# A change to a kernel

A Trainium2 kernel in raw Bass. Each change is traced through the code before it is run; then its result is given, and at the end why.

## The inputs

From the reference program:

~~~python
kernel_name = 'mk_conv_seq_d1_conv_nchw256_4bc06a'
_drawn_inputs = setup_inputs
def setup_inputs(seed: int = 0):
    np.random.seed(seed)
    _w = jnp.asarray
    def _rec_inputs():
        import jax
        import jax.numpy as jnp
        _gk = jax.random.key(seed)
        x = 7.22e-05 + 1 * jax.random.normal(jax.random.fold_in(_gk, 1), (32, 256, 32, 32), jnp.float32)
        return x
    x = _rec_inputs()
    def _L0_conv_setup():
        import jax, jax.numpy as jnp
        import numpy as np
        T_FRAME = 8
        BN_EPS = 1e-05
        def _conv1x1(x_flat, w, b):
            return jnp.einsum('oc,ncp->nop', w, x_flat) + b[None, :, None]
        key = jax.random.key(seed)
        ks = jax.random.split(key, 9)
        N, C, H, W = (32, 256, 32, 32)
        scale = 1.0 / np.sqrt(C)
        return {'x': jax.random.normal(ks[0], (N, C, H, W), dtype=jnp.float32), 'w1': jax.random.normal(ks[1], (C, C), dtype=jnp.float32) * scale, 'b1': jax.random.normal(ks[2], (C,), dtype=jnp.float32) * 0.01, 'w2': jax.random.normal(ks[3], (C, C), dtype=jnp.float32) * scale, 'b2': jax.random.normal(ks[4], (C,), dtype=jnp.float32) * 0.01, 'w0': jax.random.normal(ks[5], (C, C), dtype=jnp.float32) * scale, 'b0': jax.random.normal(ks[6], (C,), dtype=jnp.float32) * 0.01, 'gamma': jax.random.normal(ks[7], (C,), dtype=jnp.float32) * 0.1 + 1.0, 'beta': jax.random.normal(ks[8], (C,), dtype=jnp.float32) * 0.01}
    _L0_conv_all = _L0_conv_setup()
    _L0_conv_in = {k: v for k, v in _L0_conv_all.items() if k in ('w1', 'b1', 'w2', 'b2', 'w0', 'b0', 'gamma', 'beta', )}
    del _L0_conv_all
    return {
        "x": x,
        "L0_conv_w1": _L0_conv_in["w1"],
        "L0_conv_b1": _L0_conv_in["b1"],
        "L0_conv_w2": _L0_conv_in["w2"],
        "L0_conv_b2": _L0_conv_in["b2"],
        "L0_conv_w0": _L0_conv_in["w0"],
        "L0_conv_b0": _L0_conv_in["b0"],
        "L0_conv_gamma": _L0_conv_in["gamma"],
        "L0_conv_beta": _L0_conv_in["beta"],
    }
def setup_inputs(seed=0):
    import zlib
    import numpy as np
    out = dict(_drawn_inputs(seed))
    spreads = {}
    factors = {'L0_conv_b1': 8.0, 'L0_conv_b2': 8.0, 'L0_conv_b0': 8.0, 'L0_conv_beta': 8.0}
    for name, (base, spread) in spreads.items():
        noise = np.random.default_rng([zlib.crc32(name.encode()), seed]).standard_normal(out[name].shape)
        drawn = base * np.exp(spread * noise) if base else spread * noise
        out[name] = jnp.asarray(drawn.astype(out[name].dtype))
    for name, factor in factors.items():
        out[name] = (out[name] * factor).astype(out[name].dtype)
    return out
~~~

## The kernel

This version passes the check below.

~~~python
from contextlib import ExitStack
import numpy as np
import concourse.bass as bass
from concourse import mybir
from concourse.alu_op_type import AluOpType as ALU
ACT = mybir.ActivationFunctionType
F32 = mybir.dt.float32
F32R = mybir.dt.float32r
AX_X = mybir.AxisListType.X
P = 128
T = 8
SBUF_START = 16640
EPS = 1e-5
STEPS = T - 1
STRIPS = 8
SLOTS = STEPS * STRIPS
BLOCK = 32
CARRY = 4
LAG = 8
HEAD = 12
XRING = 3
STAGES = 2
N_STRIP = SLOTS
N_PAIR = SLOTS // 4
N_Z = 2 * STEPS
N_VAL = 4 * T
N_SPLIT = 2 * T
N_OUT = 4 * T
CARRIED = 16 * 16
def nth(v, per_video, index):
    return v * per_video + (index + 1)
def values_frame(k, last=False):
    step, strip = divmod(k, STRIPS)
    if k == SLOTS - 1:
        return None if last else T
    return step + 1 if strip == (STRIPS - 1 if step < 2 else 4) else None
def nth_by_two(v, per_video, index):
    assert per_video % 2 == 0 and index % 2 == 1
    return (v * (per_video // 2) + (index + 1) // 2) * 2
def units_of_slot(k):
    units = [("scores", k)]
    step, strip = divmod(k, STRIPS)
    if strip == STRIPS - 1:
        units += [("z", 2 * (step + 1) + m) for m in range(2)]
    frame = values_frame(k)
    if frame is not None:
        units += [("values", 4 * frame + j) for j in range(4)]
    return units
BUFFERS = 3
UNITS = [u for k in range(SLOTS) for u in units_of_slot(k)]
assert len(UNITS) % BUFFERS == 0
BUFFER = {u: n % BUFFERS for n, u in enumerate(UNITS)}
def before_in_buffer(unit):
    n = UNITS.index(unit) - BUFFERS
    kind, index = UNITS[n]
    return (kind, index) if n >= 0 else (kind, index - {"scores": N_STRIP, "z": N_Z, "values": N_VAL}[kind])
def out_quarter(k):
    step, eighth = divmod(k - LAG, STRIPS)
    return step, eighth // 4, eighth % 4 // 2, eighth % 2 == 1
def out_tiles(k):
    step, half, m, _ = out_quarter(k)
    if step == 0:
        return [(f, 4 * half + 2 * m + f) for f in range(2)]
    if step > 0:
        return [(step + 1, 4 * (step + 1) + 2 * half + m)]
    frame = step + 1 + STEPS
    return [(frame, 4 * frame + 2 * half + m - N_OUT)]
def conv_attention_norm(nc, x, w1, b1, w2, b2, w0, b0, gamma, beta, out):
    N, C, H, W = x.shape
    HW = H * W
    VIDEOS = N // T
    assert C == 2 * P and HW == STRIPS * P and N % T == 0
    SCALE = float(C) ** -0.5
    CW = C + 2
    HALF = HW // 2
    x_d = x.rearrange("n (c p) h w -> n p c (h w)", p=P)
    out_d = out.rearrange("n (c p) h w -> n p c (h w)", p=P)
    attended_d = nc.dram_tensor("attended", (N, P, 2, HW), F32, kind="Internal").ap()
    with ExitStack() as ctx:
        def sem(name):
            return ctx.enter_context(nc.semaphore(name))
        places = {}
        top = [SBUF_START]
        def sb(name, shape, dt, at=None):
            size = int(np.prod(shape[1:])) * 4
            places[name] = top[0] if at is None else at
            if at is None:
                top[0] += -(-size // 32) * 32
            return nc.alloc_sbuf_tensor_at(name, shape, dt, offset=places[name])
        def psum(name, shape):
            return ctx.enter_context(nc.psum_tensor(name, shape, F32))
        stats = sb("stats", [P, 2, 2 * N, 6], F32)
        gamma_c = sb("gamma_c", [P, 2], F32)
        beta_c = sb("beta_c", [P, 2], F32)
        weights_loaded = sem("weights_loaded")
        ident_zero = sem("ident_zero")
        ident_ready = sem("ident_ready")
        prep_mm = sem("prep_mm")
        prep_hi = sem("prep_hi")
        prep_ready = sem("prep_ready")
        x_loaded = sem("x_loaded")
        x_hi = sem("x_hi")
        x_split = sem("x_split")
        scores_done = sem("scores_done")
        max_done = sem("max_done")
        shift_done = sem("shift_done")
        exp_done = sem("exp_done")
        recip_done = sem("recip_done")
        probs_done = sem("probs_done")
        flipped = sem("flipped")
        carried = [sem(f"carried{i}") for i in range(2)]
        turned_hi = sem("turned_hi")
        turned_split = sem("turned_split")
        z_done = sem("z_done")
        z_hi = sem("z_hi")
        z_split = sem("z_split")
        values_done = sem("values_done")
        values_hi = sem("values_hi")
        values_split = sem("values_split")
        out_done = sem("out_done")
        out_copied = sem("out_copied")
        stats_done = sem("stats_done")
        out_stored = [sem(f"out_stored{i}") for i in range(STAGES)]
        xs = sb("xs", [P, XRING, 2, 2, HW], F32R)
        zs = sb("zs", [P, 2, 2, HW], F32R)
        vs = sb("vs", [P, 2, 2, STRIPS, C], F32R)
        ps = sb("ps", [P, 2, 2, HALF // BLOCK, STRIPS, BLOCK], F32R)
        Q = sb("Q", [P, 2, P // BLOCK, 2, STRIPS, BLOCK], F32)
        turned = sb("turned", [P, 2 * P // BLOCK, STRIPS, BLOCK], F32)
        probs = sb("probs", [P, HW], F32)
        stage = sb("stage", [P, STAGES, HALF], F32)
        mh = sb("mh", [P, 2, C], F32R)
        ml = sb("ml", [P, 2, C], F32R)
        wvh = sb("wvh", [P, 2, CW], F32R)
        wvl = sb("wvl", [P, 2, CW], F32R)
        r_bias = sb("r_bias", [P, 1], F32)
        b0_c = sb("b0_c", [P, 2], F32)
        u_c = sb("u_c", [P, 2], F32)
        b1_c = sb("b1_c", [P, 2], F32)
        b2_c = sb("b2_c", [P, 2], F32)
        ident = sb("ident", [P, P], F32)
        r_all = sb("r_all", [P, T, STRIPS], F32)
        negmax = sb("negmax", [P, 2], F32)
        shift = sb("shift", [P, 2], F32)
        total = sb("total", [P, 2], F32)
        inverse = sb("inverse", [P, 2], F32)
        xh, xl = xs[:, :, 0], xs[:, :, 1]
        zh, zl = zs[:, 0], zs[:, 1]
        vh, vl = vs[:, :, 0], vs[:, :, 1]
        ph, pl = ps[:, :, 0], ps[:, :, 1]
        sp = [psum(f"sp{i}", [P, 2, HALF]) for i in range(BUFFERS)]
        op = [psum(f"op{i}", [P, HALF]) for i in range(2)]
        FRAME = 2 * HW * 4
        homes = [("xs", 0), ("xs", 2), ("vs", 0), ("xs", 4), ("zs", 0), ("Q", 0), ("ps", 0), ("ps", 2)]
        RING = len(homes)
        ROUNDS = N // RING
        assert N % RING == 0
        pairs = [sb(f"pair{i}", [P, 2, 2, HW], F32, at=places[name] + k * FRAME) for i, (name, k) in enumerate(homes)]
        moments = sb("moments", [P, 2, 2], F32)
        varied = sb("varied", [P, 2], F32)
        root = sb("root", [P, 2], F32)
        guess = sb("guess", [P, 2], F32)
        error = sb("error", [P, 2], F32)
        gain = sb("gain", [P, 2], F32)
        offset = sb("offset", [P, 2], F32)
        chain = sem("chain")
        var_ready = sem("var_ready")
        root_ready = sem("root_ready")
        affine_ready = sem("affine_ready")
        pair_loaded = [sem(f"pair_loaded{i}") for i in range(RING)]
        pair_scaled = sem("pair_scaled")
        pair_summed = sem("pair_summed")
        pair_stored = [sem(f"pair_stored{i}") for i in range(RING)]
        w1_s, w2_s, w0_s = [sb(name, [P, 2, C], F32, at=places["Q"] + n * 2 * C * 4)
                            for n, name in enumerate(("w1_s", "w2_s", "w0_s"))]
        def strip_of(parts, k):
            blocks = parts.shape[1]
            first = k % 2 + (8 * (k // 2 % 2) if blocks == HALF // BLOCK else 0)
            return parts[:, first:first - k % 2 + 8:2].rearrange("p i j s -> p i (j s)")
        def arrival(k):
            return turned[:] if k // 2 % 2 == 0 else strips_landing[:, (k // 4) % 2]
        landing = sb("landing", [P, XRING, 2, 2, HW], F32, at=places["xs"])[:, :, 1]
        strips_landing = sb("strips_landing", list(ps.shape), F32, at=places["ps"])[:, :, 1]
        def span(a, b):
            return slice(a * P, b * P)
        with nc.Block() as block:
            @block.gpsimd
            def _(pool):
                nc.gpsimd.memset(ident[:], 0.0).then_inc(ident_zero, 1)
                pool.wait_ge(ident_zero, 1)
                nc.gpsimd.affine_select(out=ident[:], in_=ident[:], compare_op=ALU.not_equal, fill=1.0,
                                        base=0, pattern=[[-1, P]], channel_multiplier=1).then_inc(ident_ready, 1)
                def turned_lo_of(v, k):
                    half = (k // 4) % 2
                    pool.wait_ge(turned_hi, nth(v, N_STRIP, k))
                    nc.gpsimd.tensor_tensor(strip_of(pl[:, half], k), strip_of(arrival(k), k),
                                            strip_of(ph[:, half].bitcast(F32), k), ALU.subtract
                                            ).then_inc(turned_split, 1)
                for k in range(CARRY, HEAD):
                    turned_lo_of(0, k - CARRY)
                with pool.Fori(0, VIDEOS - 1) as v:
                    for k in range(HEAD, SLOTS):
                        turned_lo_of(v, k - CARRY)
                    for k in range(HEAD):
                        turned_lo_of(v + 1, k - CARRY)
                for k in range(HEAD, SLOTS + CARRY):
                    turned_lo_of(VIDEOS - 1, k - CARRY)
            @block.sync
            def _(sp_):
                for dst, src in ((w1_s, w1), (w2_s, w2), (w0_s, w0)):
                    sp_.dma_start(dst[:], src.rearrange("(t p) c -> p t c", p=P)).then_inc(weights_loaded, 16)
                with nc.allow_non_contiguous_dma(reason="five columns of 256 numbers"):
                    for dst, src in ((b1_c, b1), (b2_c, b2), (b0_c, b0), (gamma_c, gamma), (beta_c, beta)):
                        sp_.dma_start(dst[:], src.rearrange("(t p) -> p t", p=P)).then_inc(weights_loaded, 16)
                def load_x(v, frame):
                    sp_.dma_start(landing[:, frame % T % XRING], x_d[v * T + frame]).then_inc(x_loaded, 16)
                def carry(v, k):
                    sp_.wait_ge(flipped, nth(v, N_STRIP, k))
                    if k // 2 % 2 == 0 and not (isinstance(v, int) and nth(v, N_STRIP, k - 4) <= 0):
                        sp_.wait_ge(turned_split, nth_by_two(v, N_STRIP, k - 4))
                    to = arrival(k)
                    base = to.shape[1] - 2 * P // BLOCK if k // 2 % 2 else 0
                    for i in range(P // BLOCK):
                        for j in range(P // BLOCK):
                            sp_.dma_start(
                                to[BLOCK * j:BLOCK * (j + 1), base + 2 * i:base + 2 * i + 2],
                                Q[BLOCK * i:BLOCK * (i + 1), k // 2 % 2, j]).then_inc(carried[k // 2 % 2], 16)
                def load_pair(n, i):
                    sp_.dma_start(pairs[i][:, 0], attended_d[n]).then_inc(pair_loaded[i], 16)
                    sp_.dma_start(pairs[i][:, 1], x_d[n]).then_inc(pair_loaded[i], 16)
                def slot(v, k, first=False, last=False, tail=False):
                    step, strip = divmod(k, STRIPS)
                    if not tail:
                        if strip == 0:
                            sp_.wait_ge(z_done, nth(v, N_Z, 2 * step + 1))
                            load_x(v, step + 1)
                        if k % 4 == 1:
                            carry(v, k)
                    _, half, m, second = out_quarter(k)
                    if second and not (first and k < LAG):
                        for frame, tile in out_tiles(k):
                            n = v * T + (frame if tile >= 0 else frame - T)
                            sp_.wait_ge(out_copied, nth(v, N_OUT, tile))
                            sp_.dma_start(attended_d[n][:, m, half * HALF:(half + 1) * HALF],
                                          stage[:, tile % STAGES, :]).then_inc(out_stored[tile % STAGES], 16)
                    if k % 4 == 3 and not tail:
                        carry(v, k)
                    if k == SLOTS - 5 and not last and not tail:
                        sp_.wait_ge(x_hi, nth(v, N_SPLIT, 2 * 7))
                        load_x(v, T)
                for k in range(HEAD):
                    slot(0, k, first=True)
                with sp_.Fori(0, VIDEOS - 1) as v:
                    for k in range(HEAD, SLOTS):
                        slot(v, k)
                    for k in range(HEAD):
                        slot(v + 1, k)
                end = VIDEOS - 1
                left = {
                    STRIPS * 6: [(0, [(z_done, nth(end, N_Z, 2 * 6 + 1))])],
                    SLOTS - 3: [(1, [(values_done, nth(end, N_VAL, 4 * 7 + 3))])],
                    SLOTS: [(2, [(out_done, nth(end, N_OUT, 4 * 6 + 3))]),
                            (3, [(scores_done, VIDEOS * N_STRIP)]), (4, [])],
                    SLOTS + 3: [(5, [(c, VIDEOS * N_PAIR * CARRIED) for c in carried])],
                    SLOTS + 4: [(6, [(out_done, nth(end, N_OUT, 4 * 7 + 1))]), (7, [])],
                }
                for k in range(HEAD, SLOTS + LAG):
                    if k < SLOTS:
                        slot(end, k, last=True)
                    else:
                        slot(VIDEOS, k - SLOTS, tail=True)
                    if k == STRIPS * 6:
                        for s in out_stored:
                            sp_.wait_ge(s, 16 * end * N_OUT // STAGES)
                    for i, waits in left.get(k, []):
                        for done, count in waits:
                            sp_.wait_ge(done, count)
                        load_pair(i, i)
                for s in out_stored:
                    sp_.wait_ge(s, 16 * VIDEOS * N_OUT // STAGES)
                with sp_.Fori(1, ROUNDS) as g:
                    for i in range(RING):
                        sp_.wait_ge(pair_stored[i], 16 * g)
                        load_pair(g * RING + i, i)
            @block.tensor
            def _(pe):
                def product(outs, weights, movings, start=True, stop=True):
                    n = len(weights)
                    for c, (w_hi, w_lo) in enumerate(weights):
                        for w, part in ((w_hi, 0), (w_hi, 1), (w_lo, 0)):
                            for h, o in enumerate(outs):
                                mm = nc.tensor.matmul(o, w, movings[c][h][part],
                                                      start=start and c == 0 and part == 0 and w is w_hi,
                                                      stop=stop and c == n - 1 and w is w_lo)
                    return mm
                pe.wait_ge(weights_loaded, 16 * 8)
                pe.wait_ge(ident_ready, 1)
                for i in range(2):
                    for o in range(2):
                        nc.tensor.matmul(sp[0][:, i, 0:C], w1_s[:, o, span(i, i + 1)], w2_s[:, o, :],
                                         start=o == 0, stop=o == 1)
                for i in range(2):
                    for o in range(2):
                        nc.tensor.transpose(sp[1][:, i, span(o, o + 1)], w0_s[:, o, span(i, i + 1)], ident[:])
                for at, (w, b) in enumerate(((w2_s, b1_c), (w1_s, b2_c))):
                    for m in range(2):
                        for o in range(2):
                            nc.tensor.matmul(op[0][:, 2 * at + m:2 * at + m + 1], w[:, o, span(m, m + 1)],
                                             b[:, o:o + 1], start=o == 0, stop=o == 1)
                for o in range(2):
                    mm = nc.tensor.matmul(op[0][:, 4:5], b1_c[:, o:o + 1].to_broadcast([P, P]),
                                          b2_c[:, o:o + 1], start=o == 0, stop=o == 1)
                mm.then_inc(prep_mm, 1)
                def wait_buffer(v, unit):
                    kind, index = before_in_buffer(unit)
                    if kind == "scores":
                        if not (isinstance(v, int) and nth(v, N_STRIP, index) <= 0):
                            pe.wait_ge(exp_done, nth(v, N_STRIP, index))
                    elif kind == "z":
                        pe.wait_ge(z_split, nth(v, N_Z, index))
                    else:
                        pe.wait_ge(values_split, nth(v, N_VAL, index))
                def scores(v, k):
                    step, strip = divmod(k, STRIPS)
                    key = max(step - 1, 0) % XRING
                    wait_buffer(v, ("scores", k))
                    if strip == 0:
                        pe.wait_ge(z_split, nth(v, N_Z, 2 * step + 1))
                    a = span(strip, strip + 1)
                    halves = [slice(h * HALF, (h + 1) * HALF) for h in range(2)]
                    product([sp[BUFFER["scores", k]][:, h, :] for h in range(2)],
                            [(zh[:, c, a], zl[:, c, a]) for c in range(2)],
                            [[(xh[:, key, c, s], xl[:, key, c, s]) for s in halves] for c in range(2)]
                            ).then_inc(scores_done, 1)
                def make_z(v, frame):
                    for m in range(2):
                        index = 2 * frame + m
                        q = frame % STEPS % XRING
                        wait_buffer(v, ("z", index))
                        pe.wait_ge(x_split, nth(v, N_SPLIT, 2 * (frame if frame < STEPS else T) + 1))
                        halves = [slice(h * HALF, (h + 1) * HALF) for h in range(2)]
                        product([sp[BUFFER["z", index]][:, h, :] for h in range(2)],
                                [(mh[:, c, span(m, m + 1)], ml[:, c, span(m, m + 1)]) for c in range(2)],
                                [[(xh[:, q, c, s], xl[:, q, c, s]) for s in halves] for c in range(2)]
                                ).then_inc(z_done, 1)
                def make_values(v, frame):
                    q = frame % T % XRING
                    for j in range(4):
                        index = 4 * frame + j
                        wait_buffer(v, ("values", index))
                        pe.wait_ge(x_split, nth(v, N_SPLIT, 2 * frame + 1))
                        for i in range(2):
                            a = span(2 * j + i, 2 * j + i + 1)
                            mm = product([sp[BUFFER["values", index]][:, i, 0:CW]],
                                         [(xh[:, q, c, a], xl[:, q, c, a]) for c in range(2)],
                                         [[(wvh[:, c, :], wvl[:, c, :])] for c in range(2)])
                        mm.then_inc(values_done, 1)
                def attend(v, k):
                    step, half, m, second = out_quarter(k)
                    for frame, tile in out_tiles(k):
                        if not second:
                            if m == 0:
                                pe.wait_ge(turned_split, nth(v, N_STRIP, STRIPS * step + 4 * half + 3))
                                pe.wait_ge(values_split, nth(v, N_VAL, 4 * (step + 1) + 3 if step >= 0 else -1))
                            if not (isinstance(v, int) and nth(v, N_OUT, tile - 2) <= 0):
                                pe.wait_ge(out_copied, nth(v, N_OUT, tile - 2))
                        gs = range(4 * second, 4 * second + 4)
                        mm = product([op[tile % 2][:].rearrange("p (n s) -> p n s", s=BLOCK)],
                                     [(vh[:, frame % 2, g, span(m, m + 1)], vl[:, frame % 2, g, span(m, m + 1)])
                                      for g in gs],
                                     [[(ph[:, half, :, g, :], pl[:, half, :, g, :])] for g in gs],
                                     start=not second, stop=second)
                        if second:
                            mm.then_inc(out_done, 1)
                def slot(v, k, first=False, last=False):
                    step, strip = divmod(k, STRIPS)
                    scores(v, k)
                    if strip == STRIPS - 1 and not (last and step == STEPS - 1):
                        make_z(v, step + 1)
                    if not (first and k < LAG):
                        attend(v, k)
                    frame = values_frame(k, last)
                    if frame is not None:
                        make_values(v, frame)
                pe.wait_ge(prep_ready, 1)
                make_z(-1, STEPS)
                make_values(-1, T)
                for k in range(HEAD):
                    slot(0, k, first=True)
                with pe.Fori(0, VIDEOS - 1) as v:
                    for k in range(HEAD, SLOTS):
                        slot(v, k)
                    for k in range(HEAD):
                        slot(v + 1, k)
                for k in range(HEAD, SLOTS):
                    slot(VIDEOS - 1, k, last=True)
                for k in range(LAG):
                    attend(VIDEOS, k)
            @block.scalar
            def _(act):
                act.dma_start(landing[:, 0], x_d[0]).then_inc(x_loaded, 16)
                act.wait_ge(prep_mm, 1)
                nc.scalar.activation(mh[:], sp[0][:, :, 0:C], ACT.Copy, scale=SCALE).then_inc(prep_hi, 1)
                nc.scalar.activation(wvh[:, :, 0:C], sp[1][:, :, 0:C], ACT.Copy).then_inc(prep_hi, 1)
                def split_x(v, frame, c):
                    q = frame % T % XRING
                    act.wait_ge(x_loaded, 16 * nth(v, T, frame))
                    nc.scalar.activation(xh[:, q, c, :], landing[:, q, c, :], ACT.Copy).then_inc(x_hi, 1)
                def values_hi_of(v, frame):
                    for j in range(4):
                        act.wait_ge(values_done, nth(v, N_VAL, 4 * frame + j))
                        nc.scalar.activation(vh[:, frame % 2, 2 * j:2 * j + 2, :],
                                             sp[BUFFER["values", 4 * frame + j]][:, :, 0:C],
                                             ACT.Copy).then_inc(values_hi, 1)
                def z_hi_of(v, index):
                    for m in range(2):
                        act.wait_ge(z_done, nth(v, N_Z, index + m))
                        nc.scalar.activation(zh[:, m, :], sp[BUFFER["z", index + m]][:].rearrange("p a b -> p (a b)"),
                                             ACT.Identity, bias=u_c[:, m:m + 1]).then_inc(z_hi, 1)
                def turned_hi_of(v, k):
                    act.wait_ge(carried[k // 2 % 2], CARRIED * nth(v, N_PAIR, k // 4))
                    if k % 4 == 0 and not (isinstance(v, int) and v == 0 and k + CARRY - 1 < LAG):
                        act.wait_ge(out_done, nth(v, N_OUT, out_tiles(k + CARRY - 1)[-1][1]))
                    nc.scalar.activation(strip_of(ph[:, (k // 4) % 2], k), strip_of(arrival(k), k), ACT.Copy
                                         ).then_inc(turned_hi, 1)
                def copy_out(v, k):
                    _, _, m, second = out_quarter(k)
                    if second:
                        for _, tile in out_tiles(k):
                            act.wait_ge(out_done, nth(v, N_OUT, tile))
                            if not (isinstance(v, int) and nth(v, N_OUT, tile - STAGES) <= 0):
                                act.wait_ge(out_stored[tile % STAGES],
                                            16 * (v * (N_OUT // STAGES) + (tile - tile % STAGES) // STAGES))
                                act.wait_ge(stats_done, nth(v, N_OUT, tile - STAGES))
                            for r in range(2):
                                copy = nc.scalar.activation(
                                    stage[:, tile % STAGES, span(2 * r, 2 * r + 2)].rearrange(
                                        "p (k i s) -> p i k s", k=2, s=BLOCK),
                                    op[tile % 2][:, span(2 * r, 2 * r + 2)].rearrange(
                                        "p (i k s) -> p i k s", k=2, s=BLOCK),
                                    ACT.Identity, bias=b0_c[:, m:m + 1])
                            copy.then_inc(out_copied, 1)
                def slot(v, k, first=False, last=False):
                    step, strip = divmod(k, STRIPS)
                    act.wait_ge(shift_done, nth(v, N_STRIP, k))
                    if not (first and k < 1):
                        act.wait_ge(flipped, nth(v, N_STRIP, k - 1))
                    nc.scalar.activation(probs[:], sp[BUFFER["scores", k]][:].rearrange("p a b -> p (a b)"),
                                         ACT.Exp, bias=shift[:, k % 2:k % 2 + 1],
                                         accum_out=total[:, k % 2:k % 2 + 1]).then_inc(exp_done, 1)
                    if strip == STRIPS - 1 and not (last and step == STEPS - 1):
                        z_hi_of(v, 2 * (step + 1))
                    if not (first and k < CARRY):
                        turned_hi_of(v, k - CARRY)
                    if not (first and k < LAG):
                        copy_out(v, k)
                    frame = values_frame(k, last)
                    if frame is not None:
                        values_hi_of(v, frame)
                    if strip in (1, 2):
                        split_x(v, step + 1, strip - 1)
                    if k in (SLOTS - 3, SLOTS - 2) and not last:
                        split_x(v, T, k - (SLOTS - 3))
                for c in range(2):
                    split_x(0, 0, c)
                z_hi_of(-1, 2 * STEPS)
                values_hi_of(-1, T)
                for k in range(HEAD):
                    slot(0, k, first=True)
                with act.Fori(0, VIDEOS - 1) as v:
                    for k in range(HEAD, SLOTS):
                        slot(v, k)
                    for k in range(HEAD):
                        slot(v + 1, k)
                for k in range(HEAD, SLOTS):
                    slot(VIDEOS - 1, k, last=True)
                for k in range(LAG):
                    if k < CARRY:
                        turned_hi_of(VIDEOS, k - CARRY)
                    copy_out(VIDEOS, k)
                act.wait_ge(var_ready, 1)
                nc.scalar.activation(root[:], varied[:], ACT.Sqrt).then_inc(root_ready, 1)
                act.wait_ge(affine_ready, 1)
                def scale(n, i, g):
                    act.wait_ge(pair_loaded[i], 32 * (g + 1))
                    for c in range(2):
                        nc.scalar.activation(pairs[i][:, 0, c, :], pairs[i][:, 0, c, :], ACT.Identity,
                                             bias=offset[:, c:c + 1], scale=gain[:, c:c + 1]).then_inc(pair_scaled, 1)
                def store(n, i):
                    act.wait_ge(pair_summed, 2 * (n + 1))
                    act.dma_start(out_d[n], pairs[i][:, 0]).then_inc(pair_stored[i], 16)
                scale(0, 0, 0)
                for i in range(1, RING):
                    scale(i, i, 0)
                    store(i - 1, i - 1)
                with act.Fori(1, ROUNDS) as g:
                    for i in range(RING):
                        store(g * RING + i - 1, (i - 1) % RING)
                        scale(g * RING + i, i, g)
                store(N - 1, RING - 1)
                for i in range(RING):
                    act.wait_ge(pair_stored[i], 16 * ROUNDS)
            @block.vector
            def _(dve):
                nc.vector.memset(wvh[:, :, CW - 1:CW].bitcast(F32), 0.0)
                nc.vector.memset(wvl[:, :, CW - 1:CW].bitcast(F32), 0.0)
                dve.wait_ge(prep_mm, 1)
                nc.vector.tensor_scalar(u_c[:], op[0][:, 0:2], SCALE, None, ALU.mult)
                nc.vector.tensor_scalar(r_bias[:], op[0][:, 4:5], SCALE, None, ALU.mult)
                for j in range(2):
                    nc.vector.tensor_scalar(wvh[:, j, C:C + 1], op[0][:, 2 + j:3 + j], SCALE, None, ALU.mult
                                            ).then_inc(prep_hi, 1)
                dve.wait_ge(prep_hi, 4)
                for j in range(2):
                    nc.vector.scalar_tensor_tensor(out=wvl[:, j, C:C + 1], in0=op[0][:, 2 + j:3 + j], scalar=SCALE,
                                                   in1=wvh[:, j, C:C + 1].bitcast(F32), op0=ALU.mult, op1=ALU.subtract)
                nc.vector.scalar_tensor_tensor(out=ml[:], in0=sp[0][:, :, 0:C], scalar=SCALE, in1=mh[:].bitcast(F32),
                                               op0=ALU.mult, op1=ALU.subtract)
                nc.vector.tensor_tensor(wvl[:, :, 0:C], sp[1][:, :, 0:C], wvh[:, :, 0:C].bitcast(F32),
                                        ALU.subtract).then_inc(prep_ready, 1)
                def split_x(v, frame, c):
                    q = frame % T % XRING
                    dve.wait_ge(x_hi, nth(v, N_SPLIT, 2 * frame + c))
                    nc.vector.tensor_tensor(xl[:, q, c, :], landing[:, q, c, :], xh[:, q, c, :].bitcast(F32),
                                            ALU.subtract).then_inc(x_split, 1)
                def values_of(v, frame):
                    for j in range(4):
                        values = sp[BUFFER["values", 4 * frame + j]]
                        dve.wait_ge(values_hi, nth(v, N_VAL, 4 * frame + j))
                        nc.vector.tensor_scalar(r_all[:, frame % T, 2 * j:2 * j + 2], values[:, :, C], r_bias[:], None,
                                                ALU.add)
                        nc.vector.tensor_tensor(vl[:, frame % 2, 2 * j:2 * j + 2, :], values[:, :, 0:C],
                                                vh[:, frame % 2, 2 * j:2 * j + 2, :].bitcast(F32),
                                                ALU.subtract).then_inc(values_split, 1)
                def z_lo_of(v, index):
                    for m in range(2):
                        dve.wait_ge(z_hi, nth(v, N_Z, index + m))
                        nc.vector.scalar_tensor_tensor(
                            out=zl[:, m, :], in0=sp[BUFFER["z", index + m]][:].rearrange("p a b -> p (a b)"),
                            scalar=u_c[:, m:m + 1], in1=zh[:, m, :].bitcast(F32), op0=ALU.add,
                            op1=ALU.subtract).then_inc(z_split, 1)
                def statistics(v, k):
                    _, half, m, second = out_quarter(k)
                    if second:
                        for frame, tile in out_tiles(k):
                            n = (v * T + (frame if tile >= 0 else frame - T)) * 2 + half
                            dve.wait_ge(out_copied, nth(v, N_OUT, tile))
                            nc.vector.bn_stats(stats[:, m, n, :], stage[:, tile % STAGES, :]).then_inc(stats_done, 1)
                def slot(v, k, first=False, last=False):
                    step, strip = divmod(k, STRIPS)
                    two = slice(k % 2, k % 2 + 1)
                    r = r_all[:, step, strip:strip + 1]
                    dve.wait_ge(scores_done, nth(v, N_STRIP, k))
                    nc.vector.tensor_reduce(negmax[:, two], sp[BUFFER["scores", k]][:].rearrange("p a b -> p (a b)"),
                                            AX_X, ALU.max, negate=True).then_inc(max_done, 1)
                    if strip == 0:
                        dve.wait_ge(values_split, nth(v, N_VAL, 4 * step + 3))
                    dve.wait_ge(max_done, nth(v, N_STRIP, k))
                    nc.vector.scalar_tensor_tensor(out=shift[:, two], in0=negmax[:, two], scalar=r, in1=r,
                                                   op0=ALU.subtract, op1=ALU.add).then_inc(shift_done, 1)
                    dve.wait_ge(exp_done, nth(v, N_STRIP, k))
                    nc.vector.reciprocal(inverse[:, two], total[:, two]).then_inc(recip_done, 1)
                    dve.wait_ge(recip_done, nth(v, N_STRIP, k))
                    nc.vector.tensor_scalar(probs[:], probs[:], inverse[:, two], None, ALU.mult).then_inc(probs_done, 1)
                    dve.wait_ge(probs_done, nth(v, N_STRIP, k))
                    if not (isinstance(v, int) and nth(v, N_PAIR, k // 4 - 1) <= 0):
                        dve.wait_ge(carried[k // 2 % 2], CARRIED * nth(v, N_PAIR, k // 4 - 1))
                    nc.vector.transpose(Q[:, k // 2 % 2, :, k % 2].rearrange("p jj j s -> p j jj s"), probs[:]
                                        ).then_inc(flipped, 1)
                    if strip == STRIPS - 1 and not (last and step == STEPS - 1):
                        z_lo_of(v, 2 * (step + 1))
                    if not (first and k < LAG):
                        statistics(v, k)
                    frame = values_frame(k, last)
                    if frame is not None:
                        values_of(v, frame)
                    if strip in (1, 2):
                        split_x(v, step + 1, strip - 1)
                    if k in (SLOTS - 3, SLOTS - 2) and not last:
                        split_x(v, T, k - (SLOTS - 3))
                for c in range(2):
                    split_x(0, 0, c)
                z_lo_of(-1, 2 * STEPS)
                values_of(-1, T)
                for k in range(HEAD):
                    slot(0, k, first=True)
                with dve.Fori(0, VIDEOS - 1) as v:
                    for k in range(HEAD, SLOTS):
                        slot(v, k)
                    for k in range(HEAD):
                        slot(v + 1, k)
                for k in range(HEAD, SLOTS):
                    slot(VIDEOS - 1, k, last=True)
                for k in range(LAG):
                    statistics(VIDEOS, k)
                links = [0]
                def link(ins):
                    links[0] += 1
                    ins.then_inc(chain, 1)
                    dve.wait_ge(chain, links[0])
                dve.wait_ge(stats_done, VIDEOS * N_OUT)
                for c in range(2):
                    link(nc.vector.bn_aggr(moments[:, c, :], stats[:, c, :, :].rearrange("p n s -> p (n s)")))
                nc.vector.tensor_scalar(varied[:], moments[:, :, 1], EPS, None, ALU.add).then_inc(var_ready, 1)
                dve.wait_ge(root_ready, 1)
                link(nc.vector.reciprocal(guess[:], root[:]))
                for _ in range(2):
                    link(nc.vector.tensor_tensor(error[:], guess[:], guess[:], ALU.mult))
                    link(nc.vector.tensor_tensor(error[:], error[:], varied[:], ALU.mult))
                    link(nc.vector.tensor_scalar(error[:], error[:], -0.5, 1.5, ALU.mult, ALU.add))
                    link(nc.vector.tensor_tensor(guess[:], guess[:], error[:], ALU.mult))
                link(nc.vector.tensor_tensor(gain[:], guess[:], gamma_c[:], ALU.mult))
                link(nc.vector.tensor_tensor(error[:], gain[:], moments[:, :, 0], ALU.mult))
                nc.vector.tensor_tensor(offset[:], beta_c[:], error[:], ALU.subtract).then_inc(affine_ready, 1)
                with dve.Fori(0, ROUNDS) as g:
                    for i in range(RING):
                        for c in range(2):
                            dve.wait_ge(pair_scaled, 2 * (g * RING + i) + c + 1)
                            nc.vector.tensor_tensor(pairs[i][:, 0, c, :], pairs[i][:, 0, c, :], pairs[i][:, 1, c, :],
                                                    ALU.add).then_inc(pair_summed, 1)
_INS = ["x", "L0_conv_w1", "L0_conv_b1", "L0_conv_w2", "L0_conv_b2", "L0_conv_w0", "L0_conv_b0", "L0_conv_gamma",
        "L0_conv_beta"]
def kernel(**inputs):
    import numpy as _np
    import concourse.bacc as _bacc
    from concourse import mybir as _mybir
    from concourse.bass_utils import run_bass_kernel_spmd as _run
    nc = _bacc.Bacc("TRN2", target_bir_lowering=False, num_devices=1)
    arrays, args = {}, []
    for name in _INS:
        a = _np.ascontiguousarray(inputs[name])
        arrays[f"in_{name}_dram"] = a
        args.append(nc.dram_tensor(f"in_{name}_dram", a.shape, _mybir.dt.from_np(a.dtype), kind="ExternalInput").ap())
    y = nc.dram_tensor("out_0_dram", inputs["x"].shape, _mybir.dt.float32, kind="ExternalOutput").ap()
    conv_attention_norm(nc, *args, y)
    r = _run(nc, [arrays], core_ids=[0])
    return r.results[0]["out_0_dram"]
~~~

## The check

Each version is built for the chip and then run in the instruction-level simulator with its race detector on. The run must end, and the outputs must be finite and agree with the reference within bounds. A version can fail by a data race, a semaphore race, a deadlock, NaN or inf, wrong values, a read of memory that it has not written, or a refusal by the build. The simulator fills memory that was never written with NaN and refuses most reads of bytes that still belong to an earlier tile.

## Change 1, to the kernel above

~~~diff
--- before.py
+++ after.py
@@ -231,9 +231,6 @@
                 def slot(v, k, first=False, last=False, tail=False):
                     step, strip = divmod(k, STRIPS)
                     if not tail:
-                        if strip == 0:
-                            sp_.wait_ge(z_done, nth(v, N_Z, 2 * step + 1))
-                            load_x(v, step + 1)
                         if k % 4 == 1:
                             carry(v, k)
                     _, half, m, second = out_quarter(k)
@@ -243,11 +240,16 @@
                             sp_.wait_ge(out_copied, nth(v, N_OUT, tile))
                             sp_.dma_start(attended_d[n][:, m, half * HALF:(half + 1) * HALF],
                                           stage[:, tile % STAGES, :]).then_inc(out_stored[tile % STAGES], 16)
-                    if k % 4 == 3 and not tail:
-                        carry(v, k)
                     if k == SLOTS - 5 and not last and not tail:
                         sp_.wait_ge(x_hi, nth(v, N_SPLIT, 2 * 7))
                         load_x(v, T)
+                    if strip == STRIPS - 1 and not (last and step == STEPS - 1) and not tail:
+                        sp_.wait_ge(z_done, nth(v, N_Z, 2 * (step + 1) + 1))
+                        load_x(v, step + 2)
+                    if k % 4 == 3 and not tail:
+                        carry(v, k)
+                sp_.wait_ge(x_hi, 1)
+                load_x(0, 1)
                 for k in range(HEAD):
                     slot(0, k, first=True)
                 with sp_.Fori(0, VIDEOS - 1) as v:
~~~

### Trace

1. The diff by hunk.
   - Hunk 1 removes, at strip 0, the wait on `z_done` for z unit 2*step+1 and `load_x(v, step + 1)` (xs ring, `x_loaded`).
   - Hunk 2 moves `carry` at k % 4 == 3 below the stores and the `SLOTS - 5` load. It adds, at strip 7, a wait on `z_done` for unit 2*(step+1)+1 and `load_x(v, step + 2)`. Before the first slot it adds `sp_.wait_ge(x_hi, 1)` and `load_x(0, 1)`.

2. Prologue. Does `load_x(0, 1)` mix its increments with frame 0's on `x_loaded`? ScalarE issues frame 0's load and waits for 16 before the first `xh` write, whose completion makes `x_hi` 1. So frame 0 has landed before frame 1 is issued. The target is `landing[:, 1]`, disjoint from slot 0, while w1/w2/w0 sit in Q. Closed.

3. Step 0, k=7: the wait is nth(0,14,3)=4, then frame 2 goes to slot 2. Frame 1 has been split by then, since `make_z(v, 1)` waits for its `x_split`. Step 3, k=31: the wait is nth(0,14,9)=10, then frame 5 goes to slot 2. Scores of step 3 use key 2, also slot 2. TensorE issues scores(31) before z unit 9, and the Trainium skill's TensorE page states that matmuls start and complete in program order, so `z_done` 10 covers those reads. Values of frame 2 were made in step 1. Frame 4, in slot 1, is untouched. This middle trip is ordered.

4. Does the later `carry` close a cycle with the added wait? At k=7 and k=55, TensorE issues scores(k), then z, then attend (which it skips at k=7 of video 0). Z needs `x_split` and earlier buffer releases, none of which needs carry(k). SP's store at an odd eighth already waits for `out_copied`, which ScalarE gives after `z_hi_of` in the same slot, so `z_done` is met by then. The carries of k-2 and k-4 were issued earlier. No cycle appears.

5. Frame 8, k=51: `sp_.wait_ge(x_hi, nth(v, N_SPLIT, 2 * 7))` is 15 for v=0. Frame 7's load was issued at k=47 and is split at strips 1 and 2 of step 6, k=49 and 50. `load_x(v, T)` writes slot 8%8%3=0. Frame 6 held slot 0, and its values and z were made in step 5; scores of step 6 use key 5, slot 2. Ordered.

6. Last strip of a looped video, k=55, step 6, v=0. The guard `not (last and step == STEPS - 1)` is true because last is False. The wait is nth(0,14,15)=16, and the call is `load_x(v, 8)`. What did the removed line load after the same `z_done` count? At step 0 of v+1 it was frame 1, number 9, slot 1. The new line names frame 8 again, already loaded at k=51, and `frame % T % XRING` gives slot 0.

7. Who uses `landing[:, 0]`, the same bytes as `xl[:, 0]`, then? Frame 8 was split at k=53 and 54, so the bytes hold its low part. In TensorE's slot 55 the order is scores, `make_z(v, 7)`, attend, then `make_values(v, 8)`, with q=0 and `xl[:, q, c, a]` as an operand. Scores of the next video at step 0 (key 0) and step 1 (key 0) read `xl[:, 0]` too. The DMA waits only for z unit 15 and, ahead of it in the slot, for `out_copied`. Neither follows `make_values(v, 8)` or the next scores. Nor do those reads wait for this load: `make_values` waits for `x_split` nth(0,16,17)=18, met by the earlier split. Write and reads are unordered.

8. Counts: each looped video still issues eight increments of 16, frames 2 to 7 and frame 8 twice. For v=1, frame 1, ScalarE waits for 16*nth(1,8,1)=160, which the second load of frame 8 supplies. It then reads `landing[:, 1]`, holding video 0's frame 7 low part. Frame 1 of videos 1 to 3 is never loaded, so on a chip values would also be wrong later, with no hang.

9. Last video: step 5 loads frame 7 at k=47, and step 6 is excluded. The `left` loads keep their waits. Nothing new arises there.

10. Weighing: the DMA write into `xl[:, 0]` at k=55 of the first loop trip against TensorE's reads is unordered on every schedule and comes before any comparison of outputs. On a chip the stale frame 1 would give wrong values at the end. The forecast is a data race reported first.

Verdict before the run: it fails with a data race (chance of passing: 2 in 100).

### Result

The version failed with a data race.

~~~text
RaceCondition: Single-core race (core 0)
WRITE(landing_93) without proper synchronization with prior op READ(xs_52) which is PE instruction #1941, but this WRITE is only synchronized with PE instructions through #1938. The current op is SDMA packets on HWDGE queue of SP (qSPDynamicHW) engines 0,1,2,3,4,5,6,7,8,9,10,11,12,13,14,15 (#476 on engine 0).
Prior Instruction I-4452 :  PE Matmult out=[dt.float32@sp2_set:[[1024, 128], [1, 258]]] in=[dt.float32r@wvh_62_set:[[516, 128], [1, 258]], dt.float32r@xs_52_set+2048:[[12288, 128], [1, 128]]] start_tensor_calc=False stop_tensor_calc=False tile_size=(128, 128) tile_position=(0, 0) 
Current Instruction I-1294 :  SP DMACopy wait:S[z_done]>=R[SP_tmp_1291] out=[dt.float32@landing_93_set+2048:[[12288, 128], [1024, 2], [1, 1024]], R64[SP_bcreg0_lo:SP_bcreg0_hi]] in=[dt.float32@in_x_dram_set:R[SP_tmp_1229][[1024, 128], [131072, 2], [1, 1024]], R64[SP_bcreg0_lo:SP_bcreg0_hi]] queue=qSPDynamicHW mode=Copy oob_is_err=True cce_op=AluOpType.bypass single_packet=False ant_dge_precooked=True  update:S[x_loaded]+=16
~~~

## Trying a fix

Steps 6 and 7 found this: `load_x(v, step + 2)` at k=55 is the message's SP WRITE(landing_93), and `make_values(v, 8)` is the READ(xs_52) beside `wvh_62`. Step 6 must load frame T + 1 into slot 1, the next video's frame 1.

~~~diff
--- before.py
+++ after.py
@@ -246,5 +246,5 @@
                     if strip == STRIPS - 1 and not (last and step == STEPS - 1) and not tail:
                         sp_.wait_ge(z_done, nth(v, N_Z, 2 * (step + 1) + 1))
-                        load_x(v, step + 2)
+                        load_x(v, T + 1 if step == STEPS - 1 else step + 2)
                     if k % 4 == 3 and not tail:
                         carry(v, k)
~~~

Frame 9 takes slot 9%8%3=1. That slot's last reader, `make_values(v, 7)` at k=52, precedes z unit 15, whose `z_done` 16 the load awaits. That z also awaits frame 8's split, so `x_loaded` rises in order to 160. The largest frame index is 2*8+9=25, below 32. The chief risk is a cycle from the later `carry`, but z at k=55 needs no `carry(55)`, so a pass is likely. Chance of passing: 93 in 100.

The patched version passed the check.

The run confirms that frame 9 in slot 1 is ordered and that the outputs agree with the reference; the patched version was not run on a chip. The patch cures the fault: it corrects the index and adds no wait. The early load and the later `carry` both stay, so no part of the change is given up. The code shows no other place to mend, since steps 0 to 5 already named the right frame.

## Why change 1 failed

A write must be ordered after every earlier read of its bytes; that rule comes from the message. A wait on `z_done` covers TensorE's matmuls up to that z unit, and `make_values(v, 8)` comes after it. Before the change the same count released frame 1 of the next video into slot 1, so slot 0 stayed untouched.

A chip would be harmed (not run): once the second load has landed, no split rewrites slot 0 before the next video's step 0 and 1 scores, so those that follow it take raw x as the low part.

The trace in hindsight. The forecast was right. Steps 6 and 7 decided it, and the message confirms the pair and the slot.

Step 4 has one false piece. It says of k=7 and k=55 that "SP's store at an odd eighth already waits for `out_copied`", so z is met by then. At k=7 of video 0 the guard `not (first and k < LAG)` skips the store, so the added `z_done` wait stands alone there. The conclusion of no cycle is unaffected. Step 1 is loose in a detail: `carry` at k % 4 == 3 already stood below the stores. The diff moves it below the `SLOTS - 5` load and the added wait and load.

Step 7 is false in one piece: it says of `make_values(v, 8)` and all the next video's scores of steps 0 and 1 that they do not wait for this load. `make_values(v, 8)`, the read that the message names, does not. The scores from k=5 on do: `scores` at k=5 waits for `exp_done` of k=2, and ScalarE reaches that exp only after `split_x` at k=1 has waited for `x_loaded` 160, which the second load of frame 8 supplies, as step 8 says. Those scores are ordered after the write, and they read the wrong bytes.

Step 8's second fault, frame 1 of videos 1 to 3 never loaded, follows from the code, but the failing run stopped before any comparison of outputs. The patched version loads frame 9 instead and lacks it.

To carry over. When a load moves from the start of one step to the end of the previous one, evaluate its frame index at the loop's wrap-around, then check which ring slot it names and whether every read of that slot's old bytes is ordered before the load.
